# A change to a kernel

A Trainium2 kernel in Tile. Each change is traced through the code before it is run; then its result is given, and at the end why.

## The inputs

From the reference program:

~~~python
kernel_name = 'mk_macaron_d1_jaxref_r4_2dcbd9'
~~~

The reference program's inputs, by name, type and shape:

~~~text
L0_attn_x: float32 [8, 512, 512]
L0_attn_Wq: float32 [512, 1024]
L0_attn_Wk: float32 [512, 256]
L0_attn_Wv: float32 [512, 128]
L0_attn_Wo: float32 [512, 512]
L0_attn_lq1: float32 [16, 32]
L0_attn_lq2: float32 [16, 32]
L0_attn_lk1: float32 [16, 32]
L0_attn_lk2: float32 [16, 32]
L0_attn_rms_w: float32 [32]
L0_ffn_router_w: float32 [512, 16]
L0_ffn_router_b: float32 [16]
L0_ffn_expert_w: float32 [512, 512]
L0_ffn_expert_b: float32 [512]
~~~

## The kernel

This version passes the check below.

~~~python
from contextlib import ExitStack
from types import SimpleNamespace
import concourse.bass as bass
import concourse.tile as tile
from concourse import mybir
from concourse._compat import with_exitstack
from concourse.masks import make_identity
F32 = mybir.dt.float32
I32 = mybir.dt.int32
AF = mybir.ActivationFunctionType
ALU = mybir.AluOpType
AX = mybir.AxisListType
PSUM = bass.MemoryType.PSUM
P = 128
B, S, E = 8, 512, 512
NT = B * S // P
TPB = S // P
EC = E // P
H, KVH, D = 16, 4, 32
R = H // KVH
NEXP = 16
TOPK = B * S // NEXP
LAM_INIT = 0.8 - 0.6 * 1.0
LN_EPS = 1e-5
RMS_EPS = 1e-8
BIG = 1e30
C_COSQ, C_SINQ, C_COSK, C_SINK = 0, S, 2 * S, 3 * S
C_SWAP = 4 * S
C_BLK = C_SWAP + P
C_LOW = C_BLK + P
C_SEG = C_LOW + P
C_ALL = C_SEG + B
@with_exitstack
def macaron_kernel(
    ctx: ExitStack,
    tc: tile.TileContext,
    x: bass.AP,
    wq: bass.AP,
    wk: bass.AP,
    wv: bass.AP,
    wo: bass.AP,
    lq1: bass.AP,
    lq2: bass.AP,
    lk1: bass.AP,
    lk2: bass.AP,
    rms_w: bass.AP,
    router_w: bass.AP,
    router_b: bass.AP,
    expert_w: bass.AP,
    expert_b: bass.AP,
    consts: bass.AP,
    out: bass.AP,
):
    nc = tc.nc
    xt = x.rearrange("b (i p) e -> b p i e", p=P)
    outt = out.rearrange("b (i p) e -> b p i e", p=P)
    keep = ctx.enter_context(tc.tile_pool(name="keep", bufs=1))
    x_sb = [keep.tile([P, TPB, E], F32, name=f"x{b}", tag=f"x{b}") for b in range(B)]
    rb_sb = keep.tile([P, NEXP], F32, name="rb_sb")
    nc.gpsimd.dma_start(rb_sb, router_b.partition_broadcast(P))
    cst = keep.tile([P, 2 * S], F32, name="cst")
    cosk, sink = cst[:, :S], cst[:, S:]
    ident = keep.tile([P, P], F32, name="ident")
    make_identity(nc, ident)
    mpos = keep.tile([P, S], F32, name="mpos")
    nc.gpsimd.memset(mpos, 0.0)
    nc.gpsimd.affine_select(
        out=mpos, in_=mpos, compare_op=ALU.is_ge, fill=BIG, base=S - P, pattern=[[-1, S]],
        channel_multiplier=1,
    )
    hsum = keep.tile([P, 4], F32, name="hsum")
    nc.gpsimd.memset(hsum, 1.0 / D)
    for base, mult in ((0, 1), (D - 1, -1)):
        nc.gpsimd.affine_select(
            out=hsum, in_=hsum, compare_op=ALU.is_ge, fill=0.0, base=base,
            pattern=[[-D * mult, 4]], channel_multiplier=mult,
        )
    ln_eps = keep.tile([P, 1], F32, name="ln_eps")
    nc.gpsimd.memset(ln_eps, LN_EPS)
    sum4 = keep.tile([P, NEXP], F32, name="sum4")
    def pool(name, side):
        stack = ExitStack()
        p = stack.enter_context(tc.tile_pool(name=name, bufs=1, side=side, reuse_waits="tile"))
        return SimpleNamespace(tile=p.tile, close=stack.close)
    banks = ctx.enter_context(tc.tile_pool(name="ps", bufs=1, space=PSUM))
    turns = {}
    def bank(of, name, shape=(P, S)):
        n = turns[of] = turns.get(of, -1) + 1
        return banks.tile(list(shape), F32, name=name, tag=f"b{of[n % len(of)]}")
    MISC = (6, 7)
    PRE_UPDATES = {4: 2, 5: 1, 6: 1, 7: 1, 8: 1, 9: 1, 10: 1, 11: 2, 12: 2, 13: 3, 14: 3, 15: 3, 16: 3, 17: 4}
    PRE_PRODUCTS = {0: 4, 5: 3}
    EARLY = [
        ((0, 0, 1, 1), 1, (2, 2, 3, 3), (3, 3, 4, 4), 5, 6, (5, 6, 7, 8)),
        ((2, 2, 3, 3), 4, (5, 5, 6, 6), (6, 7, 7, 8), 9, 10, (9, 10, 11, 11)),
    ]
    DRAIN = (0, 0, 1, 1, 1, 1, 2, 2, 2, 2, 1, 1, 1)
    ctx.enter_context(tc.manual_schedule())
    tiny = ctx.enter_context(tc.tile_pool(name="tiny", bufs=2))
    wpool = pool("weights", "left")
    wq_sb = wpool.tile([P, EC, 2 * H * D], F32, name="wq_sb")
    wk_sb = wpool.tile([P, EC, 2 * KVH * D], F32, name="wk_sb")
    wv_sb = wpool.tile([P, EC, KVH * D], F32, name="wv_sb")
    wo_sb = keep.tile([P, 2, 2, E], F32, name="wo_sb")
    rms_sb = keep.tile([P, 1], F32, name="rms_sb")
    over = keep.tile([P, 2, 4, R], F32, name="over")
    nc.gpsimd.memset(over, -1.0)
    neglam = over.rearrange("p g (q a) r -> p (g q) a r", a=2)[:, :, 1, :]
    def load_weights():
        nc.sync.dma_start(cst, consts[:, C_COSK:C_SWAP])
        nc.sync.dma_start(wk_sb, wk.rearrange("(c p) n -> p c n", p=P))
        nc.sync.dma_start(wv_sb, wv.rearrange("(c p) n -> p c n", p=P))
        nc.sync.dma_start(wq_sb, wq.rearrange("(c p) n -> p c n", p=P))
        for g in range(KVH):
            nc.sync.dma_start(
                rms_sb[g * D : (g + 1) * D, :], rms_w.rearrange("(d o) -> d o", o=1)
            )
        wo_v = wo.rearrange("(rh rl gp par d) n -> par rh d gp rl n", rh=2, rl=2, gp=2, par=2)
        for par in range(2):
            for rh in range(2):
                p0 = (2 * par + rh) * D
                for gp in range(2):
                    nc.sync.dma_start(wo_sb[p0 : p0 + D, gp], wo_v[par, rh, :, gp])
    lsum = [keep.tile([P, H], F32, name=f"lsum{n}", tag=f"lsum{n}") for n in range(2)]
    lqk = {}
    def lambda_load(n, a, c):
        def do(pool):
            lqk[n] = [pool.tile([P, H, D], F32, name=f"l{m}t{n}", tag=f"l{m}t") for m in "qk"]
            nc.sync.dma_start(lqk[n][0], a.partition_broadcast(P))
            nc.sync.dma_start(lqk[n][1], c.partition_broadcast(P))
        return do
    def lambda_products(n):
        return lambda pool: nc.gpsimd.tensor_mul(lqk[n][0], lqk[n][0], lqk[n][1])
    def lambda_sums(n):
        return lambda pool: nc.vector.tensor_reduce(lsum[n], lqk[n][0], AX.X, ALU.add)
    def lambda_exp(n):
        return lambda pool: nc.scalar.activation(lsum[n], lsum[n], AF.Exp)
    def lambda_end(wp):
        nc.gpsimd.tensor_sub(lsum[1], lsum[1], lsum[0])
        nc.gpsimd.tensor_scalar(
            neglam, lsum[1].rearrange("p (g r) -> p g r", r=R), -LAM_INIT, None, ALU.add
        )
    def scale_wo_rows(wp):
        nc.gpsimd.tensor_scalar(rms_sb, rms_sb, 1.0 - LAM_INIT, None, ALU.mult)
    def scale_wo(q):
        def do(wp):
            nc.gpsimd.tensor_scalar(
                wo_sb[:, q // 2, q % 2], wo_sb[:, q // 2, q % 2], rms_sb, None, ALU.mult
            )
        return do
    prepare = {
        0: [lambda_load(0, lq1, lk1)],
        2: [lambda_products(0)],
        3: [lambda_sums(0), lambda_load(1, lq2, lk2)],
        4: [lambda_exp(0)],
        5: [lambda_products(1), scale_wo_rows],
        6: [lambda_sums(1), scale_wo(0), scale_wo(1)],
        7: [lambda_exp(1), lambda_end, scale_wo(2), scale_wo(3)],
    }
    def ffn(f):
        home, at = {}, {}
        buf, mvs, rstds, nmrs, xns, tps, lgps, lgT, lgs, held = ({} for _ in range(10))
        def new(kind, name, shape, dtype=F32, tag=None, **kw):
            return home[kind].tile(list(shape), dtype, name=f"{name}{f}", tag=tag or kind, **kw)
        def load():
            held["rwp"] = new("we", "rwp", [P, EC, 32], tag="rwp")
            nc.vector.memset(held["rwp"], 0.0)
            nc.sync.dma_start(
                held["rwp"][:, :, :NEXP], router_w.rearrange("(c p) n -> p c n", p=P)
            )
            held["we"] = new("we", "we", [P, EC, E])
            nc.sync.dma_start(held["we"], expert_w.rearrange("(c p) n -> p c n", p=P))
        def load_bias():
            held["eb"] = new("we", "eb", [P, E], tag="eb")
            nc.sync.dma_start(held["eb"], expert_b.partition_broadcast(P))
        def load_choice():
            held["sel"] = new("sel", "sel", [P, C_ALL - C_BLK])
            nc.sync.dma_start(held["sel"], consts[:, C_BLK:])
        def stats_tile(b, i):
            if i == 0:
                mvs[b] = tiny.tile([P, TPB, 2], F32, name=f"mv{f}_{b}", tag="mv")
            s6 = tiny.tile([P, 6], F32, name=f"s6{f}_{b}_{i}", tag="s6")
            nc.vector.bn_stats(s6, x_sb[b][:, i, :])
            nc.vector.bn_aggr(mvs[b][:, i, :], s6)
        def stats_root(b):
            rstds[b] = tiny.tile([P, TPB], F32, name=f"rstd{f}_{b}", tag="rstd", bufs=3)
            nc.scalar.activation(rstds[b], mvs[b][:, :, 1], AF.Ln, bias=ln_eps)
            nc.scalar.activation(rstds[b], rstds[b], AF.Exp, scale=-0.5)
        def stats_shift(b):
            nmrs[b] = tiny.tile([P, TPB], F32, name=f"nmr{f}_{b}", tag="nmr", bufs=3)
            nc.vector.scalar_tensor_tensor(
                nmrs[b], mvs[b][:, :, 0], -1.0, rstds[b], ALU.mult, ALU.mult
            )
        def stats(b):
            for i in range(TPB):
                stats_tile(b, i)
            stats_root(b)
            stats_shift(b)
        def normalise(b, tiles=range(TPB), engine=nc.gpsimd):
            first = None
            for i in tiles:
                xns[b, i] = new("xn", f"xn{b}_{i}_", [P, E], bufs=4)
                ins = engine.tensor_scalar(
                    xns[b, i], x_sb[b][:, i, :], rstds[b][:, i : i + 1], nmrs[b][:, i : i + 1],
                    ALU.mult, ALU.add,
                )
                first = first or ins
            return first
        def turn_pe(b, i):
            tps[b, i] = bank(at["tp"], f"tp{f}_{b}_{i}")
            xn = xns.pop((b, i))
            for c in range(EC):
                nc.tensor.transpose(
                    tps[b, i][:, c * P : (c + 1) * P], xn[:, c * P : (c + 1) * P], ident
                )
        def turn_put(b, i):
            if b not in buf:
                buf[b] = new(f"y{b}", f"y{b}_", [P, TPB, E])
            nc.scalar.copy(buf[b][:, i, :], tps.pop((b, i)))
        def turn(b, tiles):
            for i in tiles:
                turn_pe(b, i)
                turn_put(b, i)
        def logits_pe(b):
            lgps[b] = bank(at["lgp"], f"lgp{f}_{b}")
            xT = buf[b].rearrange("p i (c t) -> p c i t", c=EC)
            for c in range(EC):
                nc.tensor.matmul(
                    lgps[b][32 * c : 32 * (c + 1), :], held["rwp"][:, c, :], xT[:, c], start=True,
                    stop=True, tile_position=(0, 32 * c),
                )
        def logits_put(b):
            lgT[b] = new("lgT", f"lgT{b}_", [P, S], bufs=2)
            nc.scalar.copy(lgT[b], lgps.pop(b))
        def sums_pe(b):
            lgs[b] = bank(at["lg"], f"lg{f}_{b}", [P, TPB, NEXP])
            for i in range(TPB):
                nc.tensor.matmul(
                    lgs[b][:, i, :], lgT[b][:, i * P : (i + 1) * P], sum4, start=True, stop=True
                )
        def sums_put(b):
            if "l" not in held:
                held["l"] = new("l", "l", [P, B, TPB, NEXP])
            nc.vector.tensor_tensor(
                held["l"][:, b], lgs.pop(b), rb_sb.unsqueeze(1).to_broadcast([P, TPB, NEXP]),
                ALU.add,
            )
        products = [(b, i, c) for b in range(B) for i in range(TPB) for c in range(EC)]
        def product():
            b, i, c = products.pop(0)
            if c == 0:
                held["yps"] = bank(at["y"], f"yps{f}_{b}_{i}")
            nc.tensor.matmul(
                held["yps"], buf[b][:, i, c * P : (c + 1) * P], held["we"][:, c, :],
                start=(c == 0), stop=(c == EC - 1),
            )
            return (b, i, held["yps"]) if c == EC - 1 else None
        def product_put(b, i, yps):
            nc.scalar.copy(buf[b][:, i, :], yps)
        def product_bias(b, i):
            return nc.gpsimd.tensor_tensor(buf[b][:, i, :], buf[b][:, i, :], held["eb"], ALU.add)
        def expert(count):
            for _ in range(count):
                done = product() if products else None
                if done:
                    product_put(*done)
                    product_bias(*done[:2])
        def softmax(h):
            if h == 0:
                held["mx"] = new("mx", "mx", [P, B, TPB])
                held["pr"] = new("pr", "pr", [P, TPB, B, NEXP])
            s = slice(4 * h, 4 * h + 4)
            l, m = held["l"][:, s], held["mx"][:, s]
            l3 = l.rearrange("p b i n -> p (b i) n")
            m2 = m.rearrange("p b i -> p (b i)")
            ml = m2.unsqueeze(2).to_broadcast([P, 16, NEXP])
            nc.vector.tensor_reduce(m2, l3, AX.X, ALU.max)
            nc.vector.tensor_tensor(l3, l3, ml, ALU.subtract)
            nc.scalar.activation(l3, l3, AF.Exp)
            nc.vector.tensor_reduce(m2, l3, AX.X, ALU.add)
            nc.vector.reciprocal(m2, m2)
            nc.vector.tensor_tensor(
                held["pr"][:, :, s].rearrange("p i b n -> p b i n"), l,
                m.unsqueeze(3).to_broadcast([P, 4, TPB, NEXP]), ALU.mult,
            )
        def arrive(b, soon=-1):
            def first():
                turn(b, (0, 1))
                if b > 0:
                    expert(2)
            def second():
                turn(b, (2, 3))
                ahead = 2 if b > soon else 1
                if b + ahead < B:
                    stats(b + ahead)
                if b + 1 < B:
                    normalise(b + 1)
                if b > 0:
                    expert(1)
            def third():
                logits_pe(b)
                logits_put(b)
                expert(1 if b > 0 else 4)
                sums_pe(b)
                sums_put(b)
                if b == soon:
                    stats(b + 2)
                if b == 5:
                    softmax(0)
            return first, second, third
        def search(per_bit, behind):
            blk, low = held["sel"][:, :P], held["sel"][:, P : 2 * P]
            seg = held["sel"][:, C_SEG - C_BLK : C_SEG - C_BLK + B]
            softmax(1)
            expert(6)
            tp = bank(at["tp"], f"tps{f}", [P, TPB, P])
            for i in range(TPB):
                nc.tensor.transpose(
                    tp[:, i, :], held["pr"][:, i].rearrange("p b n -> p (b n)"), ident
                )
            expert(2)
            st = new("st", "sT", [P, S])
            nc.vector.tensor_copy(st, tp.rearrange("p i t -> p (i t)"))
            thr = tiny.tile([P, 1], I32, name=f"thr{f}", tag="thr", bufs=1)
            nc.vector.memset(thr, 0)
            gt = new("gt", "gt", [P, S])
            for bit in range(29, -1, -1):
                cand = tiny.tile([P, 1], I32, name=f"cand{f}_{bit}", tag="cand")
                nc.vector.tensor_scalar(cand, thr, 1 << bit, None, ALU.bitwise_or)
                cnt = tiny.tile([P, 1], F32, name=f"cnt{f}_{bit}", tag="cnt")
                nc.vector.tensor_scalar(
                    gt, st, cand.bitcast(F32), None, ALU.is_ge, ALU.add, accum_out=cnt
                )
                tot = bank(at["tot"], f"tot{f}_{bit}", [P, 1])
                nc.tensor.matmul(tot, blk, cnt, start=True, stop=True)
                expert(per_bit[bit % len(per_bit)])
                ge = tiny.tile([P, 1], I32, name=f"ge{f}_{bit}", tag="ge")
                nc.vector.tensor_scalar(ge, tot, TOPK - 0.5, None, ALU.is_ge)
                nc.vector.scalar_tensor_tensor(
                    thr, ge, bit, thr, ALU.logical_shift_left, ALU.bitwise_or
                )
            tf = thr.bitcast(F32)
            cg = tiny.tile([P, 1], F32, name=f"cg{f}", tag="cg", bufs=1)
            ce = tiny.tile([P, 1], F32, name=f"ce{f}", tag="ce", bufs=1)
            eq = new("eq", "eq", [P, S])
            nc.vector.tensor_scalar(eq, st, tf, None, ALU.is_equal, ALU.add, accum_out=ce)
            nc.vector.tensor_scalar(gt, st, tf, None, ALU.is_gt, ALU.add, accum_out=cg)
            expert(behind[0])
            tot = bank(at["tot"], f"tote{f}", [P, 1])
            nc.tensor.matmul(tot, low, ce, start=True, stop=False)
            nc.tensor.matmul(tot, blk, cg, start=False, stop=True)
            expert(behind[1])
            rank = new("rank", "rank", [P, S])
            nc.vector.tensor_tensor_scan(rank, eq, eq, 0.0, ALU.add, ALU.max)
            nc.vector.tensor_tensor(rank, rank, eq, ALU.mult)
            nc.vector.scalar_tensor_tensor(gt, st, tf, st, ALU.is_ge, ALU.mult)
            need = tiny.tile([P, 1], F32, name=f"need{f}", tag="need", bufs=1)
            nc.vector.tensor_scalar(need, tot, -1.0, float(TOPK), ALU.mult, ALU.add)
            nc.vector.tensor_scalar(need, need, 0.0, None, ALU.max)
            nc.vector.scalar_tensor_tensor(gt, rank, need, gt, ALU.is_le, ALU.mult)
            cps = bank(at["tot"], f"cps{f}", [P, TPB, B])
            for i in range(TPB):
                nc.tensor.matmul(
                    cps[:, i, :], gt[:, i * P : (i + 1) * P], seg, start=True, stop=True
                )
            held["wt"] = tiny.tile([P, TPB, B], F32, name=f"wt{f}", tag="wt", bufs=1)
            nc.vector.tensor_scalar(held["wt"], cps, 0.5, None, ALU.mult)
        def update(b, i):
            nc.vector.scalar_tensor_tensor(
                x_sb[b][:, i, :], buf[b][:, i, :], held["wt"][:, i, b : b + 1],
                x_sb[b][:, i, :], ALU.mult, ALU.add,
            )
        return SimpleNamespace(**{n: v for n, v in locals().items() if n != "f"})
    def attention(f0, f1, home, first_end, projections_end, drain):
        QSCALE = -1.0 / float(D) ** 0.5
        def misc(name):
            return bank(MISC, name)
        def norm_steps(at, b, st):
            mv = tiny.tile([P, TPB, 2], F32, name=f"mv{b}", tag="a_mv", bufs=1)
            rstd = tiny.tile([P, TPB], F32, name=f"rstd{b}", tag="a_rstd", bufs=1)
            nmr = tiny.tile([P, TPB], F32, name=f"nmr{b}", tag="a_nmr", bufs=1)
            hs, ps = {}, {}
            def stats(i):
                s6 = tiny.tile([P, 6], F32, name=f"s6_{b}_{i}", tag="a_s6")
                nc.vector.bn_stats(s6, x_sb[b][:, i, :])
                nc.vector.bn_aggr(mv[:, i, :], s6)
            def scale():
                nc.scalar.activation(rstd, mv[:, :, 1], AF.Ln, bias=ln_eps)
                nc.scalar.activation(rstd, rstd, AF.Exp, scale=-0.5)
            def shift():
                nc.vector.scalar_tensor_tensor(
                    nmr, mv[:, :, 0], -1.0, rstd, ALU.mult, ALU.mult
                )
            def apply(i):
                where, tag = home["h"]
                hs[i] = where.tile([P, E], F32, name=f"h{b}_{i}", tag=tag, bufs=2)
                return nc.gpsimd.tensor_scalar(
                    hs[i], x_sb[b][:, i, :], rstd[:, i : i + 1], nmr[:, i : i + 1],
                    ALU.mult, ALU.add,
                )
            def turn(i):
                ps[i] = misc(f"htp{b}_{i}")
                for c in range(EC):
                    nc.tensor.transpose(
                        ps[i][:, c * P : (c + 1) * P], hs[i][:, c * P : (c + 1) * P], ident
                    )
            def put(i):
                if i == 0:
                    st["hT"] = home["hT"].tile([P, EC, S], F32, name=f"hT{b}", tag="hT")
                nc.scalar.copy(
                    st["hT"][:, :, i * P : (i + 1) * P],
                    ps[i].rearrange("p (c t) -> p c t", c=EC),
                )
            for i in range(TPB):
                at((0, 0, 3, 3)[i], "dve", lambda i=i: stats(i))
                at((6, 7, 8, 9)[i], "pool", lambda i=i: apply(i))
                at((7, 8, 10, 10)[i], "short", lambda i=i: turn(i))
                at((7, 8, 10, 10)[i], "act mid", lambda i=i: put(i))
            at(4, "act", scale)
            at(5, "mid", shift)
        def value_steps(at, o, b, st):
            t = {}
            def pe(h):
                if h == 0:
                    t["ps"] = misc(f"vps{b}")
                for i in (2 * h, 2 * h + 1):
                    for c in range(EC):
                        nc.tensor.matmul(
                            t["ps"][:, i * P : (i + 1) * P],
                            st["hT"][:, c, i * P : (i + 1) * P], wv_sb[:, c, :],
                            start=(c == 0), stop=(c == EC - 1),
                        )
            def act():
                st["v"] = home["v"].tile([P, TPB, KVH * D], F32, name=f"v{b}", tag="v", bufs=2)
                nc.scalar.copy(st["v"].rearrange("p i d -> p (i d)"), t["ps"])
            at(o, "long", lambda: (pe(0), pe(1)))
            at(o + 1, "act mid", act)
        def rope_steps(at, o, b, gp, n, st):
            name = f"r{b}_{gp}_{n}"
            c0 = gp * P if n == 0 else (gp * R + n - 1) * P
            w = wk_sb if n == 0 else wq_sb
            t = {}
            def pe(h):
                if h == 0:
                    t["ps"] = misc(f"{name}_ps")
                for c in (2 * h, 2 * h + 1):
                    nc.tensor.matmul(
                        t["ps"], w[:, c, c0 : c0 + P], st["hT"][:, c, :],
                        start=(c == 0), stop=(c == EC - 1),
                    )
            def dve():
                f = 1.0 if n == 0 else QSCALE
                out = home[f"kq{gp}"].tile([P, S], F32, name=name, tag=f"kq{gp}_{n}")
                st["kq"][gp][n] = out
                nc.vector.scalar_tensor_tensor(out, t["ps"], f, cosk, ALU.mult, ALU.mult)
                by = home["by"].tile([P, S], F32, name=f"{name}_by", tag="by", bufs=2)
                nc.vector.scalar_tensor_tensor(by, t["ps"], -f, sink, ALU.mult, ALU.mult)
                t["sw"] = home["sw"].tile([P, S], F32, name=f"{name}_sw", tag="sw", bufs=2)
                to = t["sw"].rearrange("(h two) t -> two h t", two=2)
                of = by.rearrange("(h two) t -> two h t", two=2)
                for two in range(2):
                    nc.sync.dma_start(to[two], of[1 - two])
            def pool():
                out = st["kq"][gp][n]
                return nc.gpsimd.tensor_add(out, out, t["sw"])
            at(o, "long", lambda: (pe(0), pe(1)))
            at(o + 1, "mid", dve)
            at(o + 2, "pool", pool)
        def finish_steps(at, os, b, i, st):
            name = f"f{b}_{i}"
            t = {}
            def square():
                t["sq"] = home["sq"].tile([P, 4, P], F32, name=f"{name}_sq", tag="sq", bufs=2)
                t["u"] = tiny.tile([P, H], F32, name=f"{name}_u", tag="u")
                z2 = st["z2"][:, i * H : (i + 1) * H]
                nc.scalar.activation(t["sq"], st["aT"][i], AF.Square)
                nc.scalar.activation(t["u"], z2, AF.Square, scale=RMS_EPS**0.5)
            def sums():
                t["ss"] = misc(f"{name}_ss")
                for c in range(4):
                    nc.tensor.matmul(
                        t["ss"][:, c * 4 : (c + 1) * 4], t["sq"][:, c, :], hsum,
                        start=True, stop=True,
                    )
            def add_eps():
                nc.vector.tensor_tensor(t["u"], t["u"], t["ss"][:, :H], ALU.add)
            def root():
                nc.scalar.activation(t["u"], t["u"], AF.Ln)
                nc.scalar.activation(t["u"], t["u"], AF.Exp, scale=-0.5)
            def turn():
                t["f"] = misc(f"{name}_f")
                for c in range(4):
                    for q in range(4):
                        nc.tensor.matmul(
                            t["f"][q * D : (q + 1) * D, c * P : (c + 1) * P],
                            t["u"][:, 4 * c + q : 4 * c + q + 1].to_broadcast([P, D]), ident,
                            start=True, stop=True, tile_position=(0, q * D),
                        )
            def norm():
                t["an"] = home["sq"].tile([P, 4, P], F32, name=f"{name}_an", tag="sq", bufs=2)
                nc.vector.tensor_tensor(
                    t["an"], st["aT"][i], t["f"].rearrange("p (c q) -> p c q", c=4), ALU.mult
                )
            def pe(h):
                if h == 0:
                    t["o"] = misc(f"{name}_o")
                for c in (2 * h, 2 * h + 1):
                    nc.tensor.matmul(
                        t["o"], t["an"][:, c, :], wo_sb[:, c // 2, c % 2, :],
                        start=(c == 0), stop=(c == 3),
                    )
            def residual():
                nc.vector.tensor_add(x_sb[b][:, i, :], x_sb[b][:, i, :], t["o"])
            o0, o1, o2, o3, o4 = os
            at(o0, "act", square)
            at(o1, "short", sums)
            at(o1, "dve", add_eps)
            at(o1, "act", root)
            at(o3, "short", turn)
            at(o3, "dve", norm)
            at(o4, "long", lambda: (pe(0), pe(1)))
            at(o4 + 1, "mid", residual)
        def scores(u):
            i, n = u["i"], u["n"]
            kq = u["st"]["kq"][u["gp"]]
            u["sc"] = [
                bank((j,), f"sc{u['id']}_{j}")
                for j in range(4)
            ]
            for r, head in enumerate(u["heads"]):
                for j in range(4):
                    nc.tensor.matmul(
                        u["sc"][j][:, r * n : (r + 1) * n],
                        kq[1 + head][j * D : (j + 1) * D, i * P : (i + 1) * P],
                        kq[0][j * D : (j + 1) * D, :n], start=True, stop=True,
                    )
        def energies(u, js):
            n, nr = u["n"], u["nr"]
            if js[0] == 0:
                u["e"] = home["e"].tile([P, 4, S], F32, name=f"e{u['id']}", tag="e", bufs=2)
                u["nb"] = tiny.tile([P, 4 * R], F32, name=f"nb{u['id']}", tag="nb", bufs=4)
                u["z"] = tiny.tile([P, 2, 4 * R], F32, name=f"z{u['id']}", tag="z", bufs=4)
            for j in js:
                for r in range(nr):
                    c = j * nr + r
                    nc.vector.tensor_tensor_reduce(
                        out=u["e"][:, j, r * n : (r + 1) * n],
                        in0=u["sc"][j][:, r * n : (r + 1) * n], in1=mpos[:, S - n :],
                        scale=1.0, scalar=3e38, op0=ALU.add, op1=ALU.min,
                        accum_out=u["nb"][:, c : c + 1],
                    )
        def exps(u):
            n, nr = u["n"], u["nr"]
            for j in range(4):
                for r in range(nr):
                    c = j * nr + r
                    e = u["e"][:, j, r * n : (r + 1) * n]
                    nc.scalar.activation(
                        e, e, AF.Exp, bias=u["nb"][:, c : c + 1], scale=-1.0,
                        accum_out=u["z"][:, 0, c : c + 1],
                    )
        def factors(u):
            nr, h = u["nr"], u["heads"]
            z1 = u["z"][:, 1, : 4 * nr]
            nc.vector.reciprocal(z1, u["z"][:, 0, : 4 * nr])
            z1 = z1.rearrange("p (j r) -> p j r", j=4)
            nc.vector.tensor_tensor(
                z1, z1, over[:, u["gp"], :, h[0] : h[-1] + 1 : 2 if nr == 2 else 1], ALU.mult
            )
        def weigh(u):
            n, nr = u["n"], u["nr"]
            if nr == R:
                z = u["z"][:, :, : 4 * nr].rearrange("p k (q a r) -> p k q a r", q=2, a=2)
                fac = tiny.tile([P, 2, R], F32, name=f"fac{u['id']}", tag="fac")
                nc.gpsimd.tensor_tensor(fac, z[:, 1, :, 1, :], z[:, 0, :, 0, :], ALU.mult)
                for par in range(2):
                    e = u["e"][:, 2 * par + 1, :].rearrange("p (r n) -> p r n", r=nr)
                    nc.gpsimd.tensor_tensor(
                        e, e, fac[:, par, :].unsqueeze(2).to_broadcast([P, R, n]), ALU.mult
                    )
            else:
                for par in range(2):
                    j = 2 * par + 1
                    for r in range(nr):
                        c = j * nr + r
                        e = u["e"][:, j, r * n : (r + 1) * n]
                        nc.gpsimd.tensor_scalar(
                            e, e, u["z"][:, 1, c : c + 1], u["z"][:, 0, c - nr : c - nr + 1],
                            ALU.mult, ALU.mult,
                        )
            ed = u["e"].rearrange("p (q a) s -> p q a s", a=2)[:, :, 1, : nr * n]
            ed = ed.rearrange("p q (r n) -> p q r n", r=nr)[:, :, :, n - P :]
            for e in (ed[:, :, 0],) if nr == 1 else (ed[:, 0], ed[:, 1]):
                nc.gpsimd.affine_select(
                    out=e, in_=e, compare_op=ALU.is_ge, fill=-BIG, base=0,
                    pattern=[[0, max(nr, 2)], [-1, P]], channel_multiplier=1,
                )
        def difference(u):
            n, nr = u["n"], u["nr"]
            u["t"] = home["t"].tile([P, 2, S], F32, name=f"t{u['id']}", tag="t", bufs=3)
            u["nm"] = tiny.tile([P, 2, R], F32, name=f"nm{u['id']}", tag="nm", bufs=4)
            for par in range(2):
                for r in range(nr):
                    s = slice(r * n, (r + 1) * n)
                    u["diff"] = nc.vector.tensor_tensor_reduce(
                        out=u["t"][:, par, s], in0=u["e"][:, 2 * par, s],
                        in1=u["e"][:, 2 * par + 1, s],
                        scale=u["z"][:, 1, 2 * par * nr + r : 2 * par * nr + r + 1], scalar=3e38,
                        op0=ALU.add, op1=ALU.min, accum_out=u["nm"][:, par, r : r + 1],
                    )
        def exps2(u):
            n, nr, gp, i = u["n"], u["nr"], u["gp"], u["i"]
            z2 = u["st"]["z2"]
            for par in range(2):
                for r, rr in enumerate(u["heads"]):
                    col = i * H + (gp * 2 + rr % 2) * 4 + par * 2 + rr // 2
                    t = u["t"][:, par, r * n : (r + 1) * n]
                    nc.scalar.activation(
                        t, t, AF.Exp, bias=u["nm"][:, par, r : r + 1], scale=-1.0,
                        accum_out=z2[:, col : col + 1],
                    )
        def turn_pe(u):
            n, nr, i = u["n"], u["nr"], u["i"]
            if u["first"]:
                u["unit"]["eT"] = home["eT"].tile(
                    [P, 2, i + 1, u["width"], P], F32, name=f"eT{u['id']}", tag="eT",
                    bufs=2,
                )
            u["tp"] = [
                bank((4 + par,), f"tp{u['id']}_{par}")
                for par in range(2)
            ]
            for par in range(2):
                for c in range(i + 1):
                    for r in range(nr):
                        o = (c * nr + r) * P
                        nc.tensor.transpose(
                            u["tp"][par][:, o : o + P],
                            u["t"][:, par, r * n + c * P : r * n + (c + 1) * P], ident,
                        )
        def turn_copy(u, par):
            nr, i = u["nr"], u["i"]
            w0 = 0 if u["first"] else nr
            o = u["unit"]["eT"][:, par, :, w0 : w0 + nr, :]
            s = u["tp"][par][:, : (i + 1) * nr * P].rearrange(
                "p (c r t) -> p c r t", c=i + 1, r=nr
            )
            if par == 0:
                nc.vector.tensor_copy(o, s)
            else:
                nc.scalar.copy(o, s)
        def values_pe(u):
            i, gp, w = u["i"], u["gp"], u["width"] // 2
            eT, v = u["unit"]["eT"], u["st"]["v"]
            av = misc(f"av{u['id']}")
            u["av"] = av
            for c in range(i + 1):
                for par in range(2):
                    g = 2 * gp + par
                    for rh in range(2):
                        p0 = (2 * par + rh) * D
                        nc.tensor.matmul(
                            av[p0 : p0 + D, : w * P], v[:, c, g * D : (g + 1) * D],
                            eT[:, par, c, w * rh : w * (rh + 1), :].rearrange(
                                "p r t -> p (r t)"
                            ),
                            start=(c == 0), stop=(c == i), tile_position=(0, p0),
                        )
        def values_out(u):
            gp, i, w = u["gp"], u["i"], u["width"] // 2
            c0 = 2 * gp + u["heads"][0] % 2
            if c0 == 0:
                u["st"]["aT"][i] = home["aT"].tile(
                    [P, 4, P], F32, name=f"aT{u['id']}", tag=f"aT{i}"
                )
            nc.vector.tensor_copy(
                u["st"]["aT"][i][:, c0 : c0 + w, :].rearrange("p r t -> p (r t)"),
                u["av"][:, : w * P],
            )
        slots = {}
        def placer(k0):
            return lambda o, slot, fn: slots.setdefault((k0 + o, slot), []).append(fn)
        def fill(k, slot, after=None):
            for fn in slots.pop((k, slot), ()):
                first = fn()
                if after is not None:
                    tc.add_manual_dep(
                        first.ins, after.ins.name,
                        mybir.DependencyInfo(
                            mybir.DependencyClass.Sync, mybir.DependencyReason.DATA
                        ),
                        reason="order",
                    )
        def new_batch():
            return dict(kq=[{}, {}], aT={})
        blocks = []
        starts = []
        for b in range(B):
            for gp in range(2):
                starts.append(len(blocks))
                for i in range(TPB):
                    for unit in (
                        [[(0, 1, 2, 3)]], [[(0, 2)], [(1, 3)]], [[(0,), (2,)], [(1,), (3,)]],
                    )[min(i, 2)]:
                        info = {}
                        for heads in unit:
                            blocks.append(dict(
                                id=f"{b}_{gp}_{i}_{heads[0]}", b=b, gp=gp, i=i,
                                n=(i + 1) * P, nr=len(heads), heads=heads, unit=info,
                                width=len(heads) * len(unit), first=heads is unit[0],
                                last=heads is unit[-1],
                            ))
        K = len(blocks)
        starts.append(K)
        sts = {}
        def plan(ph):
            b, gp = divmod(ph, 2)
            at = placer(starts[ph])
            if gp == 0:
                if b < B:
                    for n, o in enumerate((0, 0, 1, 2, 3)):
                        rope_steps(at, o, b, 1, n, sts[b])
                    if b + 1 < B:
                        sts[b + 1] = new_batch()
                        norm_steps(at, b + 1, sts[b + 1])
                if b > 0:
                    finish_steps(at, (0, 1, 1, 4, 5), b - 1, 2, sts[b - 1])
                    finish_steps(at, (3, 5, 6, 7, 8), b - 1, 3, sts[b - 1])
            else:
                if b + 1 < B:
                    for n, o in enumerate((0, 0, 1, 2, 4)):
                        rope_steps(at, o, b + 1, 0, n, sts[b + 1])
                    value_steps(at, 2, b + 1, sts[b + 1])
                finish_steps(at, (4, 5, 5, 7, 9), b, 0, sts[b])
                finish_steps(at, (6, 7, 8, 9, 10), b, 1, sts[b])
                if b == B - 1:
                    for n, os in enumerate(EARLY):
                        early_steps(at, n, *os)
        def early_steps(at, b, o_stats, o_root, o_norm, o_turn, o_logits, o_sums, o_prod):
            done = {}
            for i in range(TPB):
                at(o_stats[i], "dve", lambda i=i: f1.stats_tile(b, i))
                at(o_norm[i], "pool", lambda i=i: f1.normalise(b, (i,)))
                at(o_turn[i], "short", lambda i=i: f1.turn_pe(b, i))
                at(o_turn[i], "act mid", lambda i=i: f1.turn_put(b, i))
                def products(i=i):
                    done[i] = [f1.product() for c in range(EC)][-1]
                at(o_prod[i], "long", products)
                at(o_prod[i] + 1, "act mid", lambda i=i: f1.product_put(*done[i]))
                at(o_prod[i] + 1, "pool", lambda i=i: f1.product_bias(b, i))
            at(o_root, "act", lambda: f1.stats_root(b))
            at(o_root + 1, "mid", lambda: f1.stats_shift(b))
            at(o_logits, "short", lambda: f1.logits_pe(b))
            at(o_logits, "act mid", lambda: f1.logits_put(b))
            at(o_sums, "short", lambda: f1.sums_pe(b))
            at(o_sums, "dve", lambda: f1.sums_put(b))
        sts[0] = new_batch()
        order = ("short", "long", "act mid", "mid", "dve", "act", "pool")
        pre = placer(-20)
        norm_steps(pre, 0, sts[0])
        for n in range(R + 1):
            rope_steps(pre, 12 + n, 0, 0, n, sts[0])
        updates = [(b, i) for b in range(1, B) for i in range(TPB)]
        def update_some(count):
            for _ in range(min(count, len(updates))):
                f0.update(*updates.pop(0))
        for o, count in PRE_UPDATES.items():
            pre(o, "dve", lambda count=count: update_some(count))
        for o, count in PRE_PRODUCTS.items():
            pre(o, "short", lambda count=count: f0.expert(count))
        for k in range(-20, -2):
            for slot in order:
                fill(k, slot)
        assert not updates and not f0.products
        first_end()
        value_steps(placer(-2), 0, 0, sts[0])
        for k in (-2, -1):
            for slot in order:
                fill(k, slot)
        for k in range(K + 13):
            u = blocks[k] if k < K else None
            u1, uE, u2, u3 = (blocks[k - d] if 0 <= k - d < K else None for d in (1, 2, 3, 4))
            if k in starts:
                ph = starts.index(k)
                if ph == 2 * B - 1:
                    projections_end()
                plan(ph)
                if ph < 2 * B and ph % 2 == 0:
                    sts[ph // 2]["z2"] = tiny.tile(
                        [P, TPB * H], F32, name=f"z2_{ph // 2}", tag="z2"
                    )
            if u is not None:
                u["st"] = sts[u["b"]]
            if k == 0:
                scores(u)
            if u2 is not None:
                turn_pe(u2)
            if u3 is not None and u3["last"]:
                values_pe(u3)
            fill(k, "short")
            if u1 is not None:
                factors(u1)
                weigh(u1)
            if u is not None:
                energies(u, (0,))
            if u is not None:
                energies(u, (1, 2, 3))
            if k + 1 < K:
                blocks[k + 1]["st"] = sts[blocks[k + 1]["b"]]
                scores(blocks[k + 1])
            if uE is not None:
                exps2(uE)
            if u is not None:
                exps(u)
            fill(k, "act mid")
            fill(k, "mid")
            if u2 is not None:
                turn_copy(u2, 0)
            if u2 is not None:
                turn_copy(u2, 1)
            fill(k, "long")
            if u3 is not None and u3["last"]:
                values_out(u3)
            fill(k, "dve")
            if u1 is not None:
                difference(u1)
            fill(k, "act")
            fill(k, "pool", after=u1 and u1["diff"])
            if k >= K:
                drain(k - K)
        assert not slots, list(slots)
    f0, f1 = ffn(0), ffn(1)
    Y = [f"y{b}" for b in range(B)]
    SMALL = ("xn", "lgT", "l", "mx", "pr")
    CHOICE = ("st", "gt", "eq", "rank", "sel")
    first_y, first_b, first_s = (
        pool("first_y", "right"), pool("first_b", "right"), pool("first_s", "left")
    )
    f0.home.update(dict.fromkeys([*Y[1:], "we"], first_y), y0=first_b)
    f0.home.update(dict.fromkeys(SMALL + CHOICE, first_s))
    f0.at.update(tp=(0, 1), y=(2, 3, 4), lgp=(5,), lg=(6,), tot=(7,))
    nc.scalar.preload_act_table_set("natural_log_exp_and_others")
    for i in range(TPB):
        nc.sync.dma_start(x_sb[0][:, i, :], xt[0][:, i, :])
    f0.load()
    for b in range(1, B):
        nc.sync.dma_start(x_sb[b], xt[b])
        if b == 2:
            f0.load_bias()
    f0.load_choice()
    load_weights()
    nc.gpsimd.tensor_copy(sum4, ident[:, :NEXP])
    for j in range(1, 4):
        nc.gpsimd.tensor_tensor(sum4, sum4, ident[:, 32 * j : 32 * j + NEXP], ALU.add)
    f0.stats(0)
    f0.normalise(0, (0, 1), nc.vector)
    f0.normalise(0, (2, 3))
    for b in range(B):
        for part in f0.arrive(b, soon=1):
            part()
        for fn in prepare.get(b, ()):
            fn(first_s)
    f0.search((2, 3), (2, 4))
    for i in range(TPB):
        f0.update(0, i)
    first_s.close()
    first_b.close()
    proj = pool("proj", "left")
    home = dict(
        hT=proj, kq0=proj, by=proj, sw=proj, h=(proj, "sw")
    )
    opened = {}
    def first_end():
        first_y.close()
        opened["out"], opened["blocks"] = pool("out", "right"), pool("blocks", "right")
        home.update(aT=opened["out"], sq=opened["out"], h=(opened["out"], "sq"))
        home.update(dict.fromkeys(("kq1", "v", "e", "t", "eT"), opened["blocks"]))
    def projections_end():
        proj.close()
        wpool.close()
        opened["early"] = pool("early", "left")
        f1.home.update(dict.fromkeys([*Y[:3], "we", *SMALL], opened["early"]))
        f1.at.update(tp=MISC, y=MISC, lgp=MISC, lg=MISC)
        f1.load()
        f1.load_bias()
    def blocks_end():
        opened["blocks"].close()
        opened["late"] = pool("late", "right")
        f1.home.update(dict.fromkeys([*Y[3:], *CHOICE], opened["late"]))
        f1.load_choice()
    rest = [part for b in range(len(EARLY), B) for part in f1.arrive(b)]
    def drain(k):
        if k == 0:
            f1.at.update(tp=(0, 1), y=(2, 3))
        b = len(EARLY) + k
        if k < 2:
            for i in range(TPB):
                f1.stats_tile(b, i)
        if 0 < k < 3:
            f1.stats_root(b - 1)
            f1.stats_shift(b - 1)
        if k == 1:
            f1.normalise(b - 1)
        if k == 4:
            blocks_end()
            f1.at.update(lgp=(4,), lg=(5,))
        for _ in range(DRAIN[k]):
            rest.pop(0)()
    attention(f0, f1, home, first_end, projections_end, drain)
    f1.at.update(y=(2, 3, 6), tot=(7,))
    for part in rest:
        part()
    f1.search((2,), (0, 2))
    f1.expert(len(f1.products))
    for b in range(B):
        part = 1 if b in (0, B - 1) else 2
        for i in range(TPB):
            f1.update(b, i)
            if i % part == part - 1:
                tiles = slice(i + 1 - part, i + 1)
                (nc.sync if i % (2 * part) < part else nc.scalar).dma_start(
                    outt[b][:, tiles, :], x_sb[b][:, tiles, :]
                )
    for name in ("late", "out", "early"):
        opened[name].close()
_OUT = ((B, S, E), "float32")
def _constants():
    import numpy as np
    c = np.zeros((P, C_ALL), np.float32)
    p = np.arange(P)
    theta = (1.0 / np.float32(10000.0) ** (np.arange(0, 2 * D, 2, dtype=np.float32) / np.float32(2 * D))).astype(np.float32)
    ang = np.arange(S, dtype=np.float32)[None, :] * theta[(p % (2 * D)) // 2][:, None]
    cos, sin = np.cos(ang), np.sin(ang)
    sin = np.where(p % 2 == 0, -1.0, 1.0)[:, None].astype(np.float32) * sin
    neg = np.float32(-1.0 / np.sqrt(D))
    c[:, C_COSQ : C_COSQ + S], c[:, C_SINQ : C_SINQ + S] = neg * cos, neg * sin
    c[:, C_COSK : C_COSK + S], c[:, C_SINK : C_SINK + S] = cos, sin
    c[p, C_SWAP + (p ^ 1)] = 1.0
    same = p[:, None] % NEXP == p[None, :] % NEXP
    c[:, C_BLK : C_BLK + P] = same
    c[:, C_LOW : C_LOW + P] = same & (p[:, None] // NEXP < p[None, :] // NEXP)
    c[p, C_SEG + p // NEXP] = 1.0
    return c
def kernel(**inputs):
    import numpy as np
    import concourse.bacc as bacc
    from concourse.bass_utils import run_bass_kernel_spmd
    a = {n: np.asarray(v) for n, v in inputs.items()}
    wq = a["L0_attn_Wq"].reshape(E, 2, 2, R, 2 * D).transpose(0, 1, 3, 2, 4).reshape(E, 2 * H * D)
    wo = a["L0_attn_Wo"].reshape(KVH, R, D, E).transpose(1, 0, 2, 3).reshape(E, E)
    arrays = {
        "x": a["L0_attn_x"],
        "wq": wq,
        "wk": a["L0_attn_Wk"],
        "wv": a["L0_attn_Wv"],
        "wo": wo,
        "lq1": a["L0_attn_lq1"],
        "lq2": a["L0_attn_lq2"],
        "lk1": a["L0_attn_lk1"],
        "lk2": a["L0_attn_lk2"],
        "rms_w": a["L0_attn_rms_w"],
        "router_w": a["L0_ffn_router_w"],
        "router_b": a["L0_ffn_router_b"],
        "expert_w": a["L0_ffn_expert_w"],
        "expert_b": a["L0_ffn_expert_b"],
        "consts": _constants(),
    }
    arrays = {f"in_{n}_dram": np.ascontiguousarray(v) for n, v in arrays.items()}
    nc = bacc.Bacc("TRN2", target_bir_lowering=False, num_devices=1)
    args = [
        nc.dram_tensor(n, v.shape, mybir.dt.from_np(v.dtype), kind="ExternalInput").ap()
        for n, v in arrays.items()
    ]
    args.append(
        nc.dram_tensor("out_dram", _OUT[0], mybir.dt.from_np(np.dtype(_OUT[1])), kind="ExternalOutput").ap()
    )
    with tile.TileContext(nc) as tc:
        macaron_kernel(tc, *args)
    r = run_bass_kernel_spmd(nc, [arrays], core_ids=[0])
    return r.results[0]["out_dram"]
~~~

## The check

Each version is built for the chip and then run in the instruction-level simulator with its race detector on. The run must end, and the outputs must be finite and agree with the reference within bounds. A version can fail by a data race, a semaphore race, a deadlock, NaN or inf, wrong values, a read of memory that it has not written, or a refusal by the build. The simulator fills memory that was never written with NaN and refuses most reads of bytes that still belong to an earlier tile. Tile gives a tile its slot at its first write; tiles of one tag take their slots in the order in which the code first writes them, while other ready work may be reordered; a deadlock over slots is found when the kernel is built.

## Change 1, to the kernel above

~~~diff
--- before.py
+++ after.py
@@ -68,13 +68,22 @@
         out=mpos, in_=mpos, compare_op=ALU.is_ge, fill=BIG, base=S - P, pattern=[[-1, S]],
         channel_multiplier=1,
     )
-    hsum = keep.tile([P, 4], F32, name="hsum")
+    hsum = keep.tile([P, 32], F32, name="hsum")
     nc.gpsimd.memset(hsum, 1.0 / D)
     for base, mult in ((0, 1), (D - 1, -1)):
         nc.gpsimd.affine_select(
             out=hsum, in_=hsum, compare_op=ALU.is_ge, fill=0.0, base=base,
-            pattern=[[-D * mult, 4]], channel_multiplier=mult,
+            pattern=[[-D * mult, 32]], channel_multiplier=mult,
         )
+    spread = keep.tile([P, 4, 4, D], F32, name="spread")
+    nc.gpsimd.tensor_copy(
+        spread,
+        ident.rearrange("p (c k) -> p c k", c=4)[:, :, :4].unsqueeze(3).to_broadcast([P, 4, 4, D]),
+    )
+    idle = keep.tile([P, 1], F32, name="idle")
+    nc.vector.tensor_reduce(
+        idle, ident.rearrange("p (c k) -> p c k", c=4)[:, :, 4:], AX.XY, ALU.add
+    )
     ln_eps = keep.tile([P, 1], F32, name="ln_eps")
     nc.gpsimd.memset(ln_eps, LN_EPS)
     sum4 = keep.tile([P, NEXP], F32, name="sum4")
@@ -319,11 +328,11 @@
                     tp[:, i, :], held["pr"][:, i].rearrange("p b n -> p (b n)"), ident
                 )
             expert(2)
-            st = new("st", "sT", [P, S])
+            st = new("xn", "sT", [P, S], bufs=4)
             nc.vector.tensor_copy(st, tp.rearrange("p i t -> p (i t)"))
             thr = tiny.tile([P, 1], I32, name=f"thr{f}", tag="thr", bufs=1)
             nc.vector.memset(thr, 0)
-            gt = new("gt", "gt", [P, S])
+            gt = new("xn", "gt", [P, S], bufs=4)
             for bit in range(29, -1, -1):
                 cand = tiny.tile([P, 1], I32, name=f"cand{f}_{bit}", tag="cand")
                 nc.vector.tensor_scalar(cand, thr, 1 << bit, None, ALU.bitwise_or)
@@ -342,7 +351,7 @@
             tf = thr.bitcast(F32)
             cg = tiny.tile([P, 1], F32, name=f"cg{f}", tag="cg", bufs=1)
             ce = tiny.tile([P, 1], F32, name=f"ce{f}", tag="ce", bufs=1)
-            eq = new("eq", "eq", [P, S])
+            eq = new("xn", "eq", [P, S], bufs=4)
             nc.vector.tensor_scalar(eq, st, tf, None, ALU.is_equal, ALU.add, accum_out=ce)
             nc.vector.tensor_scalar(gt, st, tf, None, ALU.is_gt, ALU.add, accum_out=cg)
             expert(behind[0])
@@ -350,7 +359,7 @@
             nc.tensor.matmul(tot, low, ce, start=True, stop=False)
             nc.tensor.matmul(tot, blk, cg, start=False, stop=True)
             expert(behind[1])
-            rank = new("rank", "rank", [P, S])
+            rank = new("xn", "rank", [P, S], bufs=4)
             nc.vector.tensor_tensor_scan(rank, eq, eq, 0.0, ALU.add, ALU.max)
             nc.vector.tensor_tensor(rank, rank, eq, ALU.mult)
             nc.vector.scalar_tensor_tensor(gt, st, tf, st, ALU.is_ge, ALU.mult)
@@ -479,23 +488,25 @@
                 t["ss"] = misc(f"{name}_ss")
                 for c in range(4):
                     nc.tensor.matmul(
-                        t["ss"][:, c * 4 : (c + 1) * 4], t["sq"][:, c, :], hsum,
-                        start=True, stop=True,
-                    )
-            def add_eps():
-                nc.vector.tensor_tensor(t["u"], t["u"], t["ss"][:, :H], ALU.add)
+                        t["ss"][32 * c : 32 * (c + 1), :P], hsum, t["sq"][:, c, :],
+                        start=True, stop=False, tile_position=(0, 32 * c),
+                    )
+                for c in range(4):
+                    nc.tensor.matmul(
+                        t["ss"][32 * c : 32 * c + 4, :P], t["u"][:, 4 * c : 4 * c + 4], ident,
+                        start=False, stop=True, tile_position=(0, 32 * c),
+                    )
             def root():
-                nc.scalar.activation(t["u"], t["u"], AF.Ln)
-                nc.scalar.activation(t["u"], t["u"], AF.Exp, scale=-0.5)
+                r = t["sq"][:, 0, :]
+                nc.scalar.activation(r, t["ss"][:, :P], AF.Ln, bias=idle)
+                nc.scalar.activation(r, r, AF.Exp, scale=-0.5)
             def turn():
                 t["f"] = misc(f"{name}_f")
                 for c in range(4):
-                    for q in range(4):
-                        nc.tensor.matmul(
-                            t["f"][q * D : (q + 1) * D, c * P : (c + 1) * P],
-                            t["u"][:, 4 * c + q : 4 * c + q + 1].to_broadcast([P, D]), ident,
-                            start=True, stop=True, tile_position=(0, q * D),
-                        )
+                    nc.tensor.matmul(
+                        t["f"][:, c * P : (c + 1) * P], spread[:, c].rearrange("p q d -> p (q d)"),
+                        t["sq"][:, 0, :], start=True, stop=True,
+                    )
             def norm():
                 t["an"] = home["sq"].tile([P, 4, P], F32, name=f"{name}_an", tag="sq", bufs=2)
                 nc.vector.tensor_tensor(
@@ -514,8 +525,7 @@
             o0, o1, o2, o3, o4 = os
             at(o0, "act", square)
             at(o1, "short", sums)
-            at(o1, "dve", add_eps)
-            at(o1, "act", root)
+            at(o1, "act mid", root)
             at(o3, "short", turn)
             at(o3, "dve", norm)
             at(o4, "long", lambda: (pe(0), pe(1)))
@@ -564,7 +574,7 @@
             z1 = u["z"][:, 1, : 4 * nr]
             nc.vector.reciprocal(z1, u["z"][:, 0, : 4 * nr])
             z1 = z1.rearrange("p (j r) -> p j r", j=4)
-            nc.vector.tensor_tensor(
+            nc.gpsimd.tensor_tensor(
                 z1, z1, over[:, u["gp"], :, h[0] : h[-1] + 1 : 2 if nr == 2 else 1], ALU.mult
             )
         def weigh(u):
@@ -832,7 +842,7 @@
     f0, f1 = ffn(0), ffn(1)
     Y = [f"y{b}" for b in range(B)]
     SMALL = ("xn", "lgT", "l", "mx", "pr")
-    CHOICE = ("st", "gt", "eq", "rank", "sel")
+    CHOICE = ("sel",)
     first_y, first_b, first_s = (
         pool("first_y", "right"), pool("first_b", "right"), pool("first_s", "left")
     )
~~~

### Trace

1. The diff, hunk by hunk.
 - `hsum` grows from [P,4] to [P,32], with its select pattern. New `keep` tiles are `spread` [P,4,4,32] and `idle` [P,1].
 - In `search`, `st`, `gt`, `eq` and `rank` move from their own tags to tag `xn`, bufs=4.
 - `sums` writes `ss` transposed, 32 rows per quadrant, in a two-matmul group. `add_eps` goes.
 - `root` reads PSUM and writes `t["sq"][:, 0, :]`. `turn` uses `spread` against it.
 - `root` moves from slot "act" to "act mid" at o1.
 - The `over` product in `factors` moves to GpSimd.
 - `CHOICE` keeps only "sel".

2. `hsum` values. The first select keeps p - 32j >= 0 and the second keeps 31 - p + 32j >= 0. At j=0 rows 0..31 survive, at j=3 rows 96..127. At j=4 the first test gives p - 128 < 0, so 0, and likewise to j=31. Columns 4..31 are written zeros, not unwritten memory.

3. `spread` and `idle`. `ident` viewed as (c k), cut to k<4, is 1 only at p = 32c+k, so `spread[32c+q, c, q, :]` = 1. Both operands are SBUF with three free dims. `idle` sums k=4..31 over both free axes: 0 on rows 32c+0..3 and 1 on rows 32c+4..31. Output [P,1] is one value per partition. `make_identity` writes `ident` before both reads.

4. Do the groups in `ss` damage each other? For c=0..3 the first matmul has M=32, output rows 32c..32c+31, 128 columns, `start=True`. The second has stationary `u[:, 4c:4c+4]` (M=4), rows 32c..32c+3, `start=False`. All four starts precede the four additions. The Trainium skill's PSUM page says a start clears bits over the bank times the written quadrants, and that groups in different quadrants are independent. Each c owns one quadrant, so its bits are set when the second matmul arrives and it adds. Start partitions 0/32/64/96 match `tile_position`.

5. Is any byte read by `root` unwritten? It reads 128 rows by 128 columns; the M=32 matmuls wrote all of them. Rows 32c+4..31 never see a matmul with `stop=True`; the same page says that on hardware that flag has no observable effect and that hardware allows a synchronised partial-sum read. Those rows hold 0, and Ln(0+1)=0, Exp(0)=1, finite. Real rows hold the mean square plus eps times z2 squared, positive, with bias 0.

6. Indices. Old `ss[t,4c+q]` is the sum of sq[p,c,t]*hsum[p,q]; new `ss[32c+q,t]` is the same sum plus u[t,4c+q] through `ident`. In `turn`, output row (q,d), column cP+t is the sum of spread[p,c,q,d]*r[p,t] = r[32c+q,t], as before. The four `turn` matmuls share a bank, each with its own start and disjoint columns; bits are cleared but not data, and none accumulates later.

7. Writing `r` over `sq[:, 0, :]`: the c=0 matmul reads it first in program order, and Tile tracks the write-after-read. Nothing reads the original squares later.

8. `sq` now lives until o3. Does tag `sq` (bufs=2, shared with `an` and `h`) cycle? A phase has 1+2+4+4 = 11 steps.
 - gp=0: sqA from 0 to 4 short; sqB from 3 act to 7 short; anA at 4 dve takes sqA's slot, free since 4 short, and ends at 5 long; h0 at 6 pool takes it and ends at 7 short; anB at 7 dve and h1 at 7 pool find both free. Both end at step 8 before h2 at 8 pool; h3 comes at 9 pool; both h tiles end at 10 short.
 - gp=1: sqC from 4 to 7 short, sqD from 6 act to 9 short, anC from 7 dve to 9 long, anD at 9 dve, ending 10 long. Next phase sqA at 0 act finds room.
 - First phase: no finish steps. Drain: same gp=0 pattern without h, and `out` stays open.
 Never more than two live; every release precedes the allocation in code order.

9. Can the earlier `root` block ACT in a ring? It waits for `sums`, in "short". Worst case, gp=1 step 7: av, f, ss in turn over banks 6 and 7, with ss waiting for av's release by `values_out` on VectorE. VectorE before that needs scores issued at step k-1, `turn_pe` at k, and `mid` work from earlier matmuls; none needs ACT after `root`. In the last phase step 7 adds two `turn_pe` tiles: the first waits for f's reader `norm`, the second for `root`, which is placed before those `turn_put` calls. No ring. The removed `add_eps` was ss's only VectorE reader, and its release now comes from `root`.

10. `search` in tag `xn`: `st`, `gt`, `eq`, `rank` make four live tiles of 2048 bytes for four slots. All `xn` tiles are transposed inside `arrive` before `search`, and no later normalise uses the tag in either `ffn`. Each new tile is written before being read: `gt` by the first `is_ge`, `rank` by the scan. `home["xn"]` is first_s or early, both open through the search.

11. `factors`: reciprocal on VectorE, then the product on GpSimd, all SBUF. `weigh` and `difference` read z1 afterwards through tracked dependencies. GpSimd waits only for a reciprocal whose input came from step k-1's exps.

12. Space at the peak, early + blocks + out, in bytes. keep: 65536+64+4096+512+2048+128+2048+4+4+64+8192+4+128+128 = 82956, with padding about 83050. tiny about 2528. early: 24576+8192+512+2048+16512 = 51840. out 12288. blocks: 10240+4096+16384+12288+32768 = 75776. The sum is about 225480. The passing version has about 223300 here, already above 208 KiB, so that reserve is not what binds in this build; against 224 KiB = 229376 about 3900 bytes remain. The attention peak is about 222800. The first phase shrinks by 8192 and grows by about 2180.

13. Weighing. No certain fault was found. The riskiest new access is the `Ln` read of all 128 rows of `ss`, closed by the M=32 `start=True` matmuls with zero `hsum` columns and by `idle`. Next is the longer life of `sq`, closed by the step-by-step slot count. Residual doubt lies in the space margin and in the partly stopped group. The forecast is a pass.

Verdict before the run: it passes the check (chance of passing: 82 in 100).

### Result

The version deadlocked.

~~~text
DeadlockException: Deadlock detected!
Tile f7_1_ss_14265 (needed by I-14266, InstMatmult from kernel.py::490) is waiting for a slot of tag 'b7' of pool 'ps' (bufs=1); all of that tag's slots are held by yps1_0_1_14231.
If the tiles on a line above must be live at the same time, raise bufs= for their tag or give some of them another tag.
  line 987, in kernel: with tile.TileContext(nc) as tc:
~~~

## Trying a fix

`f7_1_ss` cannot be written while `yps1_0_1` holds the one slot of `b7`. In the last gp=1 phase the misc order is `yps1_0_1` (step 6, "long"), batch 7's `f` for i=0, then `ss` for i=1 (step 7, "short"). The holder's reader, `product_put`, stood in "act mid" of step 7. The change put `root` into that list too, and `finish_steps` registers it first. ScalarE therefore waits in `root` for `ss`, `ss` waits for `product_put`, and that stands behind `root`. Step 9 missed this holder. Returning `root` to "act" would make another ring: the second early `tp` of step 7 needs the bank of `ss`, and its `turn_put` would precede `root`. The early `product_put` must come first, for every i.

~~~diff
--- before.py
+++ after.py
@@ -757,5 +757,5 @@
                     done[i] = [f1.product() for c in range(EC)][-1]
                 at(o_prod[i], "long", products)
-                at(o_prod[i] + 1, "act mid", lambda i=i: f1.product_put(*done[i]))
+                at(o_prod[i] + 1, "short", lambda i=i: f1.product_put(*done[i]))
                 at(o_prod[i] + 1, "pool", lambda i=i: f1.product_bias(b, i))
             at(o_root, "act", lambda: f1.stats_root(b))
~~~

Each early `product_put` now reads a product issued one step earlier and precedes `exps2`, `exps` and `root` on ScalarE. Recounting banks 6 and 7 from step 3 to the drain finds every holder released without later ScalarE work: step 7 runs put, `root`, then both `turn_put` calls. No space is added. The remaining risk is a hidden fault, chiefly the partly stopped group in `ss` or a missed wait in the drain. Chance of passing: 83 in 100.

The patched version passed the check.

The run confirms the cure for the check; the patched version was not run on a chip. "The early `product_put` must come first, for every i" is too strong: only batch 0's i=1 had `root` ahead of it in one list. The edit also puts all eight early copies ahead of that step's `exps2` on ScalarE, and ahead of its `exps` where the step still has a block of its own; the other seven did not need to move to break the reported ring. The second ring, with `root` back in "act", was not run. No part of the change is lost.

## Why change 1 failed

The rule is the check's own: a tile waits until the last use of its slot's holder, and an engine that runs its queue in order cannot reach that use from behind an instruction that waits for the new tile. Before the change `add_eps` read `ss` on VectorE in "dve", and `root` ran in the later "act" slot, behind every "act mid" copy.

On a chip. The build stops while the instructions are being ordered, so no program exists and nothing reaches a chip.

The trace in hindsight. Step 9 went wrong at "No ring." Its "In the last phase step 7 adds two `turn_pe` tiles" is true but incomplete: it left out the early product's bank, although `f1.at.update(tp=MISC, y=MISC, lgp=MISC, lg=MISC)` puts it in banks 6 and 7. It checked that `root` precedes the `turn_put` calls but never listed the `product_put` queued behind it. Its "av, f, ss" is wrong for step 7 too: block offset 3 is not `last`, so no `av` is issued there.

Step 10 is loose: the first two f1 batches are transposed by `early_steps`, not in `arrive`; that still happens before `search`.

Step 12 miscounts `eT`: its largest tile, at i=3 with width 2, is 2 * 4 * 2 * 128 * 4 = 8192 bytes, so two buffers take 16384, not 32768. The `blocks` pool is then 59392 bytes and the peak about 209100; the kernel before the change had about 206900 and the attention peak is about 206400. All are below 208 KiB (212992), so its statement that the passing version was already above 208 KiB is false. Space was not the fault.

The patched version keeps `spread`, the longer life of `sq` and the partly stopped group in `ss`, so its pass shows that the doubts of step 13 about them were no fault for the check.

To carry over. When the reader of a tile moves earlier in the queue of an in-order engine, find in each phase, special last phase included, the last use of whatever held that tile's slot before. If that use runs on the same engine it must be queued ahead of the reader; if it runs on another engine, it must not wait, directly or through others, for work queued behind the reader.
